# A change to a kernel

A Trainium2 kernel in Tile. Each change is traced through the code before it is run; then its result is given, and at the end why.

## The inputs

From the reference program:

~~~python
kernel_name = 'mk_decoder_preln_d2_seqx_r4_4db693'
~~~

The reference program's inputs, by name, type and shape:

~~~text
x: float32 [8, 256, 256]
ctx_2048: float32 [8, 256, 512]
itok_Bx1_68_817: int32 [8, 1]
L0_attn_Wq: float32 [256, 256]
L0_attn_bq: float32 [256]
L0_attn_Wk: float32 [256, 256]
L0_attn_bk: float32 [256]
L0_attn_Wv: float32 [256, 256]
L0_attn_bv: float32 [256]
L0_attn_Wo: float32 [256, 256]
L0_attn_bo: float32 [256]
L0_xattn_b: float32 [256]
L0_ffn_gate_w: float32 [256, 8]
L0_ffn_experts: float32 [8, 256, 256]
L1_attn_Wq: float32 [256, 256]
L1_attn_Wk: float32 [256, 256]
L1_attn_Wv: float32 [256, 256]
L1_attn_Wo: float32 [256, 256]
L1_xattn_Wq: float32 [256, 1024]
L1_xattn_Wkv: float32 [512, 2048]
L1_xattn_null_kv: float32 [2, 64]
L1_xattn_Wout: float32 [1024, 256]
L1_xattn_ln_scale: float32 [256]
L1_xattn_ln_bias: float32 [256]
L1_ffn_router_DE: float32 [256, 8]
L1_ffn_w1_eDF: float32 [8, 256, 704]
L1_ffn_w3_eDF: float32 [8, 256, 704]
L1_ffn_w2_eFD: float32 [8, 704, 256]
L1_ffn_ws1_DF: float32 [256, 704]
L1_ffn_ws3_DF: float32 [256, 704]
L1_ffn_ws2_FD: float32 [704, 256]
~~~

## The kernel

This version passes the check below. Parts that the changes do not touch are left out, as marked.

~~~python
import math
from contextlib import ExitStack
from functools import partial
import numpy as np
import concourse.bass as bass
import concourse.tile as tile
from concourse import mybir
from concourse._compat import with_exitstack
from concourse.masks import make_identity
F32 = mybir.dt.float32
BF16 = mybir.dt.bfloat16
I32 = mybir.dt.int32
# ... lines 13 to 15 left out
AX = mybir.AxisListType
PSUM = bass.MemoryType.PSUM
DRAM = bass.MemoryType.DRAM
P = 128
B, S, D = 8, 256, 256
NT = B * S // P
H, HD = 16, 16
HP = 32
CTX = 512
XH, XD = 16, 64
E = 8
# ... lines 27 to 30 left out
SLOTS = NT + E - 1
FIRST = 2 * FF
TILES = NT + E // 2
# ... lines 34 to 40 stand in the diff
    keep = ctx.enter_context(tc.tile_pool(name="keep", bufs=1))
    dram = ctx.enter_context(tc.tile_pool(name="dram", bufs=1, space=DRAM))
    odd_i, filled_i, rare_i = (keep.tile([P, 1], I32, name=n) for n in ("odd_i", "filled_i", "rare_i"))
# ... lines 44 to 58 left out
def beyond(ctx: ExitStack, tc: tile.TileContext, out: bass.AP, pos_i, exp_i, xs, packs, yo, stored):
    nc = tc.nc
    one = ctx.enter_context(tc.tile_pool(name="o1", bufs=1))
    work = ctx.enter_context(tc.tile_pool(name="o2", bufs=2))
    mm = ctx.enter_context(tc.tile_pool(name="omm", bufs=2, space=PSUM))
# ... lines 64 to 69 left out
        ps = mm.tile([P, 2, P], F32, tag="tr", name="tr")
# ... lines 71 to 110 left out
    for j in range(NT):
        was, more = (work.tile([P, D], F32, tag=n, name=n, bufs=4) for n in ("was", "more"))
        get = nc.sync.dma_start(was, ov[j])
        for put in stored:
            tc.add_manual_dep(get.ins, put.ins.name, landed, reason="written above")
# ... lines 116 to 126 left out
):
    nc = tc.nc
    const = ctx.enter_context(tc.tile_pool(name="const", bufs=1))
    small = ctx.enter_context(tc.tile_pool(name="small", bufs=4))
# ... lines 131 to 148 left out
    bs = wa.tile([P, 3, D], F32, name="bias")
# ... lines 150 to 172 left out
    nc.vector.tensor_reduce(
        mask2, ident.rearrange("p (g m d) -> p m g d", g=4, m=2), AX.XY, ALU.add
    )
    dens = const.tile([P, 3, NT, H], F32, name="dens")
# ... lines 177 to 179 left out
        to = packs[e, :, : 2 * FIRST].rearrange("p (c f) -> p c f", c=2)
# ... lines 181 to 184 left out
        to, w2 = packs[e, :, 2 * FIRST :].rearrange("p (c d) -> p c d", d=D), a["L1_ffn_w2_eFD"][e]
        nc.sync.dma_start(to[:, :full, :], w2[: full * P].rearrange("(c p) d -> p c d", p=P))
        nc.sync.dma_start(to[:tail, full, :], w2[full * P :])
    def norm_stats(views, eps, pool, tag):
        n = len(views)
        st = pool.tile([P, 2, 6], F32, tag=f"{tag}st", name=f"{tag}st")
        mv = pool.tile([P, 2, 2], F32, tag=f"{tag}mv", name=f"{tag}mv")
        for i, v in enumerate(views):
            nc.vector.bn_stats(st[:, i, :], v)
            nc.vector.bn_aggr(mv[:, i, :], st[:, i, :])
        ve = pool.tile([P, 2], F32, tag=f"{tag}ve", name=f"{tag}ve")
        nc.vector.tensor_scalar(ve[:, :n], mv[:, :n, 1], eps, None, ALU.add)
        rs = pool.tile([P, 2], F32, tag=f"{tag}rs", name=f"{tag}rs")
        nc.gpsimd.tensor_tensor(rs[:, :n], ve[:, :n], mhalf[:, :n], ALU.pow)
        return mv, rs
    def normed(dst, src, mv, rs, i):
        return nc.vector.tensor_scalar(dst, src, mv[:, i, 0:1], rs[:, i : i + 1], ALU.subtract, ALU.mult)
    def layernorm_T(b, work, mm, bufs=2):
        xn = work.tile([P, 2, D], F32, tag="xn", name="xn", bufs=bufs)
        mv, rs = norm_stats([x[:, 2 * b + t, :] for t in range(2)], 1e-5, small, "ln")
        for t in range(2):
            last = normed(xn[:, t, :], x[:, 2 * b + t, :], mv, rs, t)
        return last, transposed(xn, work, mm, "xnT", bufs=bufs)
# ... lines 208 to 212 left out
    def transposed(rows, work, mm, tag, dst=None, bufs=2):
        ps = mm.tile([P, 2, 2 * P], F32, tag="mm", name="tr")
        for t in range(2):
            for c in range(2):
                nc.tensor.transpose(ps[:, c, t * P : (t + 1) * P], rows[:, t, c * P : (c + 1) * P], ident)
        if dst is None:
            dst = work.tile([P, 2, 2 * P], F32, tag=tag, name=tag, bufs=bufs)
        nc.scalar.copy(dst, ps)
        return dst
# ... lines 222 to 224 left out
        engine.memset(t[:, :, :, HD : HD + 1], 1.0)
        return t
    def put_values(engine_copy, v_pad, t, v):
# ... lines 228 to 235 stand in the diff
            self.kT, self.qm, self.v_pad, self.scale, self.causal, self.bias = kT, qm, v_pad, scale, causal, bias
            self.dens, self.exps = dens, {}
            self.attT = work.tile([P, 2, S], F32, tag="attT", name="attT")
# ... lines 239 to 241 left out
        def scores(self, step):
            c, kt, q0 = self.queries(step)
            n = S - q0
            st = scp.tile([P, 4, 2, S], F32, tag="sc", name="st")
            for r in range(4):
                rows = slice(HP * r, HP * r + HP)
# ... lines 248 to 254 stand in the diff
            pTs = []
            for k in range(2):
                pT = work.tile([P, 2, 2, S], F32, tag="pT", name="pT", bufs=4)
                kb = {} if self.bias is None else {"bias": self.bias[:, kt : kt + 1]}
                nc.scalar.activation(
                    pT[:, :, :, :n], st[:, 2 * k : 2 * k + 2, :, :n], AF.Exp, scale=self.scale, **kb
                )
                if self.causal:
                    nc.gpsimd.affine_select(
                        out=pT[:, :, :, :P],
                        in_=pT[:, :, :, :P],
                        compare_op=ALU.is_ge,
                        fill=0.0,
                        base=0,
                        pattern=[[0, 2], [0, 2], [1, P]],
                        channel_multiplier=-1,
                    )
                pTs.append(pT)
            self.exps[step] = pTs
        def values(self, step):
            c, kt, q0 = self.queries(step)
            if kt == 0:
                self.o, self.begun = op.tile([P, 2, S], F32, tag="o", name="o"), {}
            o, pTs = self.o, self.exps.pop(step)
            for m in range(2):
                for j in range(4):
                    made = nc.tensor.matmul(
                        o[HP * j : HP * j + HP, m, q0:],
                        self.v_pad[:, kt, 8 * c + 2 * j + m, :],
                        pTs[j // 2][:, j % 2, m, : S - q0],
# ... lines 285 to 288 left out
                    if kt == 0 and m == 0:
                        self.begun[j] = made
                    else:
                        tc.add_manual_dep(
# ... lines 293 to 300 stand in the diff
        by_q = work.tile([P, 2, n, HP], F32, tag="by_q", name="by_q")
        nc.vector.transpose(by_q.rearrange("p m n w -> p (m n w)"), o.rearrange("p m q -> p (m q)"))
        r = r.rearrange("p (m n) -> p m n", m=2)
        nc.vector.reciprocal(r, by_q[:, :, :, HD])
        both = work.tile([P, n, 2, HD], F32, tag="both", name="att")
        nc.vector.tensor_tensor(
            both.rearrange("p n m d -> p m n d"),
            by_q[:, :, :, :HD],
            r.unsqueeze(3).to_broadcast([P, 2, n, HD]),
            ALU.mult,
        )
        nc.vector.transpose(dst, both.rearrange("p n m d -> p (n m d)"))
    def rotary(qk, t, layer, work):
        qc = work.tile([P, 2 * H, HD], F32, tag="qc", name="qc")
        nc.vector.tensor_tensor(
            qc,
            qk.rearrange("p (h d) -> p h d", d=HD),
            cos[:, t, :].unsqueeze(1).to_broadcast([P, 2 * H, HD]),
            ALU.mult,
        )
        qs = work.tile([P, 2 * H, HD], F32, tag="qs", name="qs")
        if layer == 0:
            of = "p (h i s) -> p s h i"
            src, dst = qk.rearrange(of, s=2, i=HD // 2), qs.rearrange("p h (i s) -> p s h i", s=2)
            sn = sin0[:, t, :].rearrange("p (i s) -> p s i", s=2)
        else:
            of = "p (h s i) -> p s h i"
            src, dst = qk.rearrange(of, s=2, i=HD // 2), qs.rearrange("p h (s i) -> p s h i", s=2)
            sn = sin1[:, t, :].rearrange("p (s i) -> p s i", s=2)
        for s in range(2):
            nc.vector.tensor_tensor(
                dst[:, s],
                src[:, 1 - s],
                sn[:, s, :].unsqueeze(1).to_broadcast([P, 2 * H, HD // 2]),
                ALU.mult,
            )
        return qc.rearrange("p h d -> p (h d)"), qs.rearrange("p h d -> p (h d)")
    class SelfAttention:
        def __init__(self, b, layer, w, wo, bias, v_pad):
            self.b, self.layer, self.w, self.wo, self.bias, self.v_pad = b, layer, w, wo, bias, v_pad
        def load(self):
            if self.layer == 0 and self.b > 1:
# ... lines 343 to 354 stand in the diff
        def projected(self, ps, t, lo, hi):
            for c in range(2):
                product(ps, self.xnT[:, c, bass.ts(t, P)], self.w[:, c, lo:hi], c == 0, c == 1)
        def heads(self, t):
            qk = mm.tile([P, 2 * D], F32, tag="mm", name="qk")
            self.projected(qk, t, 0, 2 * D)
# ... lines 361 to 367 stand in the diff
            put_values(nc.scalar.copy, self.v_pad, t, v[:, :D])
        def begin(self):
            kT = transposed(self.qkr[:, :, D:], work, mm, "kT")
            qps = mm.tile([P, 2, S], F32, tag="mm", name="qps")
            for t in range(2):
# ... lines 373 to 385 stand in the diff
            nc.vector.tensor_tensor(xt, xt, ps, ALU.add)
    kbias = const.tile([P, B, 2], F32, name="kbias")
    mask2a = const.tile([P, B, 2], F32, name="mask2a")
    tokid = const.tile([P, 2], F32, name="tokid")
    def key_tables():
        tok_i = const.tile([P, 2], I32, name="tok_i")
        nc.gpsimd.iota(tok_i, [[P, 2]], base=0, channel_multiplier=1)
        nc.vector.tensor_copy(tokid, tok_i)
        seq = const.tile([P, B], F32, name="seq")
        nc.vector.tensor_copy(seq, seq_i)
        alive = const.tile([P, B], F32, name="alive")
        nc.vector.tensor_scalar(alive, seq, 1.0, None, ALU.is_ge)
        for t in range(2):
            hid = small.tile([P, B], F32, tag="hid", name="hid")
            nc.vector.tensor_scalar(hid, seq, tokid[:, t : t + 1], -1.0e12, ALU.is_le, ALU.mult)
            nc.vector.scalar_tensor_tensor(kbias[:, :, t], hid, keyb[:, t : t + 1], alive, ALU.add, ALU.mult)
        nc.vector.tensor_tensor(
            mask2a,
            mask2.unsqueeze(1).to_broadcast([P, B, 2]),
            alive.unsqueeze(2).to_broadcast([P, B, 2]),
            ALU.mult,
        )
    class CrossAttention:
        def __init__(self, b, v_pad):
            self.b, self.v_pad = b, v_pad
        def load(self):
            self.kT = work.tile([P, 2, S], F32, tag="memk", name="memk")
            nc.sync.dma_start(self.kT, a["ctx_T"][self.b, :D].rearrange("(c p) t -> p c t", p=P))
            self.mem = work.tile([P, 2, D], F32, tag="memv", name="memv")
            nc.sync.dma_start(self.mem, a["ctx_2048"][self.b, :, D:].rearrange("(t p) f -> p t f", p=P))
# ... lines 416 to 427 stand in the diff
            for t in range(2):
                for c in range(2):
                    nc.tensor.transpose(qps[:, c, bass.ts(t, P)], self.xn[:, t, bass.ts(c, P)], ident)
            qm = masked_queries(work, qps, mask2a[:, b, :])
            mine = dens[:, 1, 2 * b : 2 * b + 2]
            self.core = Core(self.kT, qm, self.v_pad, HD**-0.5, False, kbias[:, b, :], mine)
        def out(self):
            b = self.b
            ps = mm.tile([P, 2, D], F32, tag="mm", name="oR")
            for t in range(2):
                for c in range(2):
                    nc.tensor.transpose(ps[:, t, bass.ts(c, P)], self.core.attT[:, c, bass.ts(t, P)], ident)
            xb = x[:, 2 * b : 2 * b + 2, :]
            nc.vector.tensor_tensor(xb, xb, ps, ALU.add)
    first = ExitStack()
    pads = first.enter_context(tc.tile_pool(name="pads", bufs=1))
    padv = [padded_values(pads, f"padv{i}", engine) for i, engine in enumerate((nc.vector, nc.gpsimd))]
    work = first.enter_context(tc.tile_pool(name="aw", bufs=2))
    banks = ExitStack()
    mm = banks.enter_context(tc.tile_pool(name="amm", bufs=3, space=PSUM))
# ... lines 448 to 450 left out
    offset = pads.tile([P, D], F32, name="offset")
    def turn():
        for t in range(2):
            qc, qs = rotary(bs[:, :2, :].rearrange("p i d -> p (i d)"), t, 0, work)
            nc.vector.tensor_tensor(turned[:, t, :], qc, qs, ALU.add)
    def add_up():
        ps = mm.tile([P, 2 * D], F32, tag="mm", name="ps")[:, :D]
        bvw = work.tile([P, 2, P], F32, tag="qc", name="bvw")
        nc.vector.tensor_copy(bvw, bv.unsqueeze(2).to_broadcast([P, 2, P]))
        for c in range(2):
            nc.tensor.matmul(ps, bvw[:, c, :], wo0[:, c, :], start=c == 0, stop=c == 1)
        nc.vector.tensor_tensor(offset, bs[:, 2, :], ps, ALU.add)
    w_exp = ExitStack()
    one = w_exp.enter_context(tc.tile_pool(name="b1", bufs=1, side="right"))
    bwork = w_exp.enter_context(tc.tile_pool(name="b2", bufs=2, side="right"))
# ... lines 466 to 469 left out
    def expert_tables():
# ... lines 471 to 474 left out
        nc.gpsimd.dma_start(xs.rearrange("(s p) d -> p s d", p=P), zero.unsqueeze(1).to_broadcast([P, TILES, D]))
        nc.gpsimd.dma_start(
            ye[COMMON * P :].rearrange("(s p) d -> p s d", p=P), zero.unsqueeze(1).to_broadcast([P, TILES - COMMON, D])
        )
        nc.gpsimd.dma_start(yo.rearrange("(s p) d -> p s d", p=P), zero.unsqueeze(1).to_broadcast([P, TILES - COMMON + 1, D]))
        for e in range(E):
            nc.gpsimd.dma_start(packs[e, FF % P :, 2 * FIRST + FF // P * D :], zero[FF % P :])
    def slot_tables():
        key_i = one.tile([P, E, TOP], I32, name="key_i")
        nc.gpsimd.iota(key_i, [[1, E], [E, TOP]], base=0, channel_multiplier=0)
        key = one.tile([P, S], F32, name="key")
        nc.vector.tensor_copy(key, key_i.rearrange("p e r -> p (e r)"))
        kps = mm.tile([P, 2, 2 * P], F32, tag="mm", name="kps")
        keycol = one.tile([P, 2], F32, name="keycol")
        for h in range(2):
            nc.tensor.transpose(kps[:, h, :P], key[:, bass.ts(h, P)], ident)
        nc.vector.tensor_copy(keycol, kps[:, :, 0])
        for h in range(2):
            nc.vector.tensor_scalar(later[:, h, :], key, keycol[:, h : h + 1], None, ALU.is_gt)
        num_i = one.tile([P, S], I32, name="num_i")
        nc.gpsimd.iota(num_i, [[1, S]], base=0, channel_multiplier=0)
        nc.vector.tensor_copy(num, num_i)
# ... lines 497 to 535 stand in the diff
            nc.tensor.transpose(vps[:, bass.ts(t, P)], gt[:, t].rearrange("p b e -> p (b e)"), ident)
        v = bwork.tile([nb * E, S], F32, tag="v", name="v")
        nc.scalar.copy(v, vps)
        top = bwork.tile([nb * E, 2, TOP], F32, tag="top", name="top")
        place = bwork.tile([nb * E, TOP], U32, tag="place", name="place")
        for r in range(0, TOP, 8):
            nc.vector.max(top[:, 1, r : r + 8], v)
# ... lines 543 to 548 stand in the diff
        idx_row = bwork.tile([P, nb, S], F32, tag="idx_row", name="idx_row")
        nc.sync.dma_start(
            idx_row.rearrange("p b s -> p (b s)"), slots[0:1, :].to_broadcast([P, nb * S])
        )
        by_half = bwork.tile([2 * nb, 2, P], F32, tag="by_half", name="by_half")
        nc.sync.dma_start(by_half, slots.rearrange("k (q s) -> q k s", s=P))
        yield
        cps = mm.tile([P, 2, 2 * nb], F32, tag="mm", name="cps")
        for k in range(2):
            nc.tensor.transpose(cps[:, k, :], by_half[:, k, :], ident[: 2 * nb, : 2 * nb])
        col = bwork.tile([P, 2, 2 * nb], F32, tag="col", name="col")
        nc.vector.tensor_copy(col, cps)
        over = bwork.tile([P, 2 * nb], F32, tag="over", name="over")
        weight = bwork.tile([P, 2 * nb], F32, tag="weight", name="weight")
        apart = mybir.DependencyInfo(mybir.DependencyClass.Sync, mybir.DependencyReason.DATA)
        picks = []
        def picked(b):
            pick = bwork.tile([P, 2, S], F32, tag="pick", name="pick")
            for t in range(2):
                nc.gpsimd.tensor_scalar(pick[:, t, :], idx_row[:, b, :], tokid[:, t : t + 1], None, ALU.is_equal)
            picks.append(pick)
        picked(0)
        yield
        for b in range(nb):
            pick, put = picks[b], bwork.tile([P, 2, S], F32, tag="put", name="put")
            rps = mm.tile([P, 2, S], F32, tag="mm", name="rps")
            for c in range(2):
                for t in range(2):
                    product(rps[:, c, :], xn[:, 2 * b + t, bass.ts(c, P)], pick[:, t, :], t == 0, t == 1)
            rT = bwork.tile([P, 2, S], F32, tag="rT", name="rT")
            rows_made = nc.scalar.copy(rT, rps)
            yield
            y = mm.tile([P, 2, D], F32, tag="mm", name="y")
# ... lines 582 to 591 left out
            for h in range(2):
                q = 2 * b + h
                junk = bwork.tile([P, S], F32, tag="junk", name="junk")
                for made in (
# ... lines 596 to 605 left out
                ):
                    tc.add_manual_dep(made.ins, rows_made.ins.name, apart, reason="one entry's at a time")
# ... lines 608 to 610 left out
            ys = bwork.tile([P, 2, D], F32, tag="ys", name="ys")
# ... lines 612 to 617 left out
            back = mm.tile([P, 2, D], F32, tag="mm", name="back")
# ... lines 619 to 624 left out
    units = []
    for b in range(0, B, 2):
        for i in range(2):
            units.append(SelfAttention(b + i, 0, wqkv0, wo0, (turned, offset), padv[i]))
        for i in range(2):
            units.append(CrossAttention(b + i, padv[i]))
    wqkv1, wo1 = weights("l1_wqkv", 3 * D, None), weights("l1_wo", D, None)
    sin1 = const.tile([P, 2, HD], F32, name="sin1")
    for b in range(B):
        units.append(SelfAttention(b, 1, wqkv1, wo1, None, padv[b % 2]))
    nc8 = XH // 2
    def weights_x():
        w_exp.close()
        wd = ctx.enter_context(tc.tile_pool(name="wd", bufs=1, side="right"))
        wproj = ExitStack()
# ... lines 640 to 658 left out
    def tables_x(wd, wq_x, wout_x, nkrow, nvcol):
        wn = wd.tile([P, 2, 2, XD], F32, name="wn")
        nc.gpsimd.memset(wn, 0.0)
        for k in range(2):
            byk = work.tile([P, XH, XD], F32, tag="pT", name="byk", bufs=4)
            nc.vector.tensor_tensor(
                byk,
                wq_x[:, k, :].rearrange("p (h d) -> p h d", d=XD),
                nkrow.unsqueeze(1).to_broadcast([P, XH, XD]),
                ALU.mult,
            )
            for i in range(2):
                nc.vector.tensor_reduce(
                    wn[:, k, :, HP * i : HP * i + nc8 // 2],
                    byk.rearrange("p (c i g) d -> p i g c d", i=2, g=2)[:, i],
                    AX.X,
# ... lines 675 to 677 left out
        nc.vector.tensor_reduce(own, ident.rearrange("p (g w) -> p g w", g=2), AX.X, ALU.add)
# ... lines 679 to 681 left out
        for c in range(nc8):
            at = HP * (c % 2) + c // 2
            nc.vector.tensor_copy(nvs[:, c, at : at + XD + 1 : XD], own)
        nvw = wd.tile([P, D], F32, name="nvw")
        ps = mm.tile([P, 2, S], F32, tag="mm", name="nvw")
        for c in range(nc8):
            nc.tensor.matmul(ps[:, 0, :], nvs[:, c, :], wout_x[:, c, :], start=c == 0, stop=c == nc8 - 1)
        nc.vector.tensor_copy(nvw, ps[:, 0, :])
        hot = wd.tile([P, nc8, HP], F32, name="hot8")
        nc.gpsimd.memset(hot, 0.0)
# ... lines 692 to 759 stand in the diff
        if n == 2:
            nc.sync.dma_start(wqkv1, a["l1_wqkv"].rearrange("(c p) f -> p c f", p=P))
            nc.sync.dma_start(wo1, a["l1_wo"].rearrange("(c p) f -> p c f", p=P))
            nc.sync.dma_start(sin1, a["sin_halves"].rearrange("(t p) d -> p t d", p=P))
        if n + 2 < len(units):
            units[n + 2].load()
        for k in range(4):
            if k < 3:
# ... lines 768 to 777 stand in the diff
        opening.close()
    wn, nvw, hot8 = tables_x(wd, wq_x, wout_x, nkrow, nvcol)
    order.close()
    for t in range(2):
        units[-1].out(t)
    first.close()
    banks.close()
    banks = ExitStack()
    mm = banks.enter_context(tc.tile_pool(name="xmm", bufs=3, space=PSUM))
# ... lines 787 to 804 left out
    w_s = ExitStack()
# ... lines 806 to 809 left out
    def load_router():
        router = pool_s.tile([P, 2, E], F32, name="router")
        nc.gpsimd.dma_start(router, a["L1_ffn_router_DE"].rearrange("(c p) e -> p c e", p=P))
        shared.update(router=router, xnT=pool_s.tile([P, 2, B * S], F32, name="xnTe"))
# ... lines 814 to 817 left out
    def hidden(mid, first, n, pair, silu):
        for i in range(NFC):
# ... lines 820 to 827 left out
            yield nc.vector.tensor_tensor(mid[:fw, i, :n], sl, h3, ALU.mult)
    def hidden_shared(q, pair, silu):
        def first(h, lo):
            for c in range(2):
                nc.tensor.matmul(
                    h, shared["ws13"][:, c, lo : lo + P], shared["xnT"][:, c, bass.ts(q, 2 * S)], start=c == 0, stop=c == 1
# ... lines 834 to 838 left out
        for dst, p, q in ((t1, b12, b11), (t2, b22, t1), (t3, b22, b12), (t4, b21, t2)):
            nc.vector.tensor_tensor(dst, p, q, ALU.subtract)
        return b11, b21, b22, t4, t1, t2, t3
    def hidden_seven(q, of_w, sx, mm, pair, spare):
        mid, xnT, lo = shared["mid_s"][q % 2], shared["xnT"], 2 * S * q
# ... lines 844 to 851 left out
        def chunks(first, n):
# ... lines 853 to 858 left out
            def product_of(which, bank, fresh):
                for k in range(n):
                    made = nc.tensor.matmul(
# ... lines 862 to 874 left out
            zb = mm.tile([P, 2 * S], F32, tag="mm", name="hz")[:, : n * S]
# ... lines 876 to 915 left out
        ht = mm.tile([P, 2 * S], F32, tag="mm", name="ht")
# ... lines 917 to 925 left out
    def routed_norm(b, work):
        xn = work.tile([P, 2, D], F32, tag="y", name="xne", bufs=1)
        mv, rs = norm_stats([x[:, 2 * b + t, :] for t in range(2)], 1e-5, small, "ln")
# ... lines 929 to 936 left out
        ps = mm.tile([P, 2, D], F32, tag="mm", name="sc")
# ... lines 938 to 964 left out
        nc.gpsimd.memset(tile_of("at", E + 1, 2)[:, 0, :], 0.0)
# ... lines 966 to 982 left out
    def counted():
        hotf = route["hot"].rearrange("p j e -> p (j e)")
        counts = op.tile([P, 2 * NT * E + 1], F32, tag="o", name="counts")
# ... lines 986 to 989 left out
        nc.vector.tensor_copy(route["run"][:, NT // 2 :, :].rearrange("p j e -> p (j e)"), counts[:, :n])
        nc.vector.tensor_copy(route["before"].rearrange("p j e -> p (j e)"), counts[:, n : 2 * n])
        nc.vector.tensor_scalar(route["odd"], counts[:, 2 * n :], P - 0.5, None, ALU.is_lt)
    def null_cross_attention(phase):
        work = phase.enter_context(tc.tile_pool(name="d2", bufs=2))
        wsum = wproj.enter_context(tc.tile_pool(name="wsum", bufs=1, side="right"))
        scale = XD**-0.5
# ... lines 997 to 999 left out
                ps = mm.tile([P, 2, S], F32, tag="mm", name="fm")
# ... lines 1001 to 1082 left out
            zb = mm.tile([P, 2 * S], F32, tag="mm", name=f"{name}z")
# ... lines 1084 to 1100 left out
        def vals(v, ctxT):
            for t in range(2):
                for hh in range(0, XH, 8):
                    ps = mm.tile([P, 8, XD], F32, tag="mm", name="vps")
                    lo = (XH + hh) * XD
                    for cc in range(CTX // P):
                        product(
                            ps.rearrange("p h d -> p (h d)"),
                            ctxT[:, cc, bass.ts(t, P)],
                            wkv_x[:, cc, lo : lo + 8 * XD],
                            cc == 0,
                            cc == CTX // P - 1,
                        )
                    nc.scalar.copy(v[:, t, hh : hh + 8, :], ps)
        def null_key(xnT):
            nps = mm.tile([P, 2, S], F32, tag="mm", name="nps")
# ... lines 1117 to 1121 left out
        def weighted(kT, v, qT):
# ... lines 1123 to 1137 left out
            def sums(c, both):
                for g in range(2):
                    at = XD * g + HP * (c % 2)
# ... lines 1141 to 1157 left out
                o = mm.tile([P, 2, S], F32, tag="mm", name="ox")
# ... lines 1159 to 1175 left out
        def reciprocals(b, den, en):
# ... lines 1177 to 1180 left out
            rs = work.tile([P, nc8, S], F32, tag="rs", name="rs", bufs=1)
            for g in range(2):
                for i in range(2):
                    at = XD * g + HP * i
# ... lines 1185 to 1212 left out
        def outward(b, oT, en):
            y = work.tile([P, 2, D], F32, tag="y", name="yx", bufs=1)
            ps = mm.tile([P, 2, D], F32, tag="mm", name="wo")
# ... lines 1216 to 1221 left out
            mv, rs = norm_stats([y[:, t, :] for t in range(2)], 1e-6, small, "lx")
            for t in range(2):
                xt = x[:, 2 * b + t, :]
# ... lines 1225 to 1236 left out
        _, xnT = layernorm_T(0, work, mm, 1)
# ... lines 1238 to 1247 left out
        order = ExitStack()
        for b in range(B):
# ... lines 1250 to 1253 left out
            if more:
                _, xnT = layernorm_T(b + 1, work, mm, 1)
# ... lines 1256 to 1258 left out
            else:
# ... lines 1260 to 1264 left out
                sums = phase.enter_context(tc.tile_pool(name="sums", bufs=1, side="right"))
# ... lines 1266 to 1306 left out
        with tc.manual_schedule(engines={mybir.EngineType.PE, mybir.EngineType.DVE}):
            for i, _ in enumerate(quarter(1)):
                if i == 0:
                    xn = routed_norm(B - 1, work)
# ... lines 1311 to 1319 left out
    def token_experts(phase):
        one = phase.enter_context(tc.tile_pool(name="e1", bufs=1))
        work = phase.enter_context(tc.tile_pool(name="e2", bufs=2))
        wts = phase.enter_context(tc.tile_pool(name="e3", bufs=4))
        mm = phase.enter_context(tc.tile_pool(name="emm", bufs=4, space=PSUM))
# ... lines 1325 to 1332 left out
            ps = mm.tile([P, 2 * D], F32, tag="mm", name="out")[:, :D]
# ... lines 1334 to 1340 left out
        def joined(q, mid, i):
            xt = x[:, 4 * q + i, :]
            nc.vector.tensor_tensor(xt, xt, outward(mid, ws2, i * P), ALU.add)
# ... lines 1344 to 1349 left out
        order = ExitStack()
        order.enter_context(tc.manual_schedule(engines={mybir.EngineType.PE, mybir.EngineType.DVE}))
# ... lines 1352 to 1355 left out
        run, spare, half = route["run"], route["sums"], NT // 2
        for d in (1, 2, 4, 8):
# ... lines 1358 to 1360 left out
            run, spare = spare, run
# ... lines 1362 to 1374 left out
        at = route["at"]
# ... lines 1376 to 1380 left out
        begin = one.tile([P, 2, E], F32, name="begin")
# ... lines 1382 to 1392 left out
        nc.vector.tensor_tensor(place, rank_in, route["before"], ALU.add)
# ... lines 1394 to 1446 left out
        def rows(t):
            xr = work.tile([P, D], F32, tag="xr", name="xr", bufs=4)
            get = nc.gpsimd.dma_start(xr, xs[bass.ts(t, P), :])
            for put in puts:
                tc.add_manual_dep(get.ins, put.ins.name, landed, reason="a tile's rows come from any token")
            return xr
# ... lines 1453 to 1467 left out
            ps = mm.tile([P, 2, 2 * P], F32, tag="mm", name="xrp")
# ... lines 1469 to 1486 left out
            ps = mm.tile([P, 2 * D], F32, tag="mm", name="out")[:, :D]
# ... lines 1488 to 1521 left out
        with tc.manual_schedule(engines={mybir.EngineType.PE, mybir.EngineType.SP}):
# ... lines 1523 to 1526 left out
        with tc.manual_schedule(engines={mybir.EngineType.PE}):
# ... lines 1528 to 1537 left out
        with tc.issue_after(last.ins), tc.manual_schedule(engines={mybir.EngineType.DVE}):
# ... lines 1539 to 1553 left out
def general(ctx: ExitStack, tc: tile.TileContext, a: dict, out: bass.AP):
    nc = tc.nc
    const = ctx.enter_context(tc.tile_pool(name="const", bufs=1))
    small = ctx.enter_context(tc.tile_pool(name="small", bufs=4))
# ... lines 1558 to 1626 left out
    def norm_stats(views, eps, pool, tag):
        n = len(views)
        st = pool.tile([P, 2, 6], F32, tag=f"{tag}st", name=f"{tag}st")
        mv = pool.tile([P, 2, 2], F32, tag=f"{tag}mv", name=f"{tag}mv")
        for i, v in enumerate(views):
            nc.vector.bn_stats(st[:, i, :], v)
            nc.vector.bn_aggr(mv[:, i, :], st[:, i, :])
        ve = pool.tile([P, 2], F32, tag=f"{tag}ve", name=f"{tag}ve")
        nc.vector.tensor_scalar(ve[:, :n], mv[:, :n, 1], eps, None, ALU.add)
        rs = pool.tile([P, 2], F32, tag=f"{tag}rs", name=f"{tag}rs")
        nc.gpsimd.tensor_tensor(rs[:, :n], ve[:, :n], mhalf[:, :n], ALU.pow)
        return mv, rs
    def normed(dst, src, mv, rs, i):
        nc.vector.tensor_scalar(dst, src, mv[:, i, 0:1], rs[:, i : i + 1], ALU.subtract, ALU.mult)
    def layernorm_T(b, work, mm):
        xn = work.tile([P, 2, D], F32, tag="xn", name="xn")
        mv, rs = norm_stats([x[:, 2 * b + t, :] for t in range(2)], 1e-5, small, "ln")
# ... lines 1644 to 1646 left out
    def transposed(rows, work, mm, tag, dst=None):
        ps = mm.tile([P, 2, 2 * P], F32, tag="mm", name="tr")
        for t in range(2):
            for c in range(2):
                nc.tensor.transpose(ps[:, c, t * P : (t + 1) * P], rows[:, t, c * P : (c + 1) * P], ident)
        if dst is None:
            dst = work.tile([P, 2, 2 * P], F32, tag=tag, name=tag)
        nc.scalar.copy(dst, ps)
        return dst
# ... lines 1656 to 1664 left out
        ps = ps_pool.tile([P, 4, P], F32, tag="mm", name="hT")
# ... lines 1666 to 1669 left out
    def attention(pad, shift, v_aug, scale, causal, pools):
        work, mm, smp, stp, op = pools
# ... lines 1672 to 1702 left out
        q0 = P if causal else 0
        n = 2 * S - q0
        def scores(h):
            c, rows = h // 4, slice(HP * (h % 4), HP * (h % 4) + shift + 1)
            st = stp.tile([P, 2 * S], F32, tag="st", name="st")
            pT = work.tile([P, 2 * S], F32, tag="pT", name="pT", bufs=4)
            nc.tensor.matmul(st[:, :S], kT[rows, c, :P], qT[rows, c, :], start=True, stop=not causal)
            if causal:
                nc.tensor.matmul(st[:, :P], identb, mask_kq, start=False, stop=True)
            nc.tensor.matmul(st[:, S:n], kT[rows, c, P:], qT[rows, c, q0:], start=True, stop=not causal)
            if causal:
                nc.tensor.matmul(st[:, S:n], identb, mask_kq, start=False, stop=True)
            nc.scalar.activation(pT[:, :n], st[:, :n], AF.Exp, scale=scale)
            return pT
        def values(h, pT):
            for t in range(2):
                tiles = range(t + 1) if causal else range(2)
                for kt in tiles:
                    at = kt * S + t * P - (q0 if kt else 0)
# ... lines 1722 to 1739 left out
    def self_attention(b, layer, w, wo, bias, pad, pools):
        work, mm = pools[:2]
        _, xnT = layernorm_T(b, work, mm)
        v_aug = work.tile([P, 2, H, HD + 1], F32, tag="v_aug", name="v_aug")
        nc.gpsimd.memset(v_aug[:, :, :, HD : HD + 1], 1.0)
        for t in range(2):
# ... lines 1746 to 1753 left out
            qk = mm.tile([P, 2 * D], F32, tag="mm", name="qk")
            projected(qk, 0, 2 * D)
            v = mm.tile([P, 2 * D], F32, tag="mm", name="v")
            projected(v[:, :D], 2 * D, 3 * D)
            nc.scalar.copy(v_aug[:, t, :, :HD], v[:, :D].rearrange("p (h d) -> p h d", d=HD))
            qc = work.tile([P, 2 * H, HD], F32, tag="qc", name="qc")
# ... lines 1760 to 1765 left out
            qs = work.tile([P, 2 * H, HD], F32, tag="qs", name="qs")
# ... lines 1767 to 1786 left out
        attT = transposed(att, work, mm, "attT")
        for t in range(2):
            ps = mm.tile([P, 2 * D], F32, tag="mm", name="ao")[:, :D]
# ... lines 1790 to 1808 left out
    def cross_attention(b, pad, pools):
        work, mm = pools[:2]
# ... lines 1811 to 1814 left out
        mv, rs = norm_stats([x[:, 2 * b + t, :] for t in range(2)], 1e-5, small, "ln")
        for t in range(2):
            heads = mem[:, t, :].rearrange("p (s h d) -> p s h d", s=2, d=HD)
# ... lines 1818 to 1834 left out
    with ExitStack() as phase:
        pads = phase.enter_context(tc.tile_pool(name="pads0", bufs=1))
# ... lines 1837 to 1850 left out
    def chosen_experts(phase):
        one = phase.enter_context(tc.tile_pool(name="b1", bufs=1))
        work = phase.enter_context(tc.tile_pool(name="b2", bufs=2))
        mm = phase.enter_context(tc.tile_pool(name="bmm", bufs=2, space=PSUM))
        acc = phase.enter_context(tc.tile_pool(name="bacc", bufs=2, space=PSUM))
        yps = phase.enter_context(tc.tile_pool(name="by", bufs=2, space=PSUM))
        sums = phase.enter_context(tc.tile_pool(name="bs", bufs=2, space=PSUM))
        xn = one.tile([P, NT, D], F32, name="xnb")
        lg = sums.tile([P, NT, E], F32, tag="sum", name="lg")
        for b in range(B):
            mv, rs = norm_stats([x[:, 2 * b + t, :] for t in range(2)], 1e-5, small, "ln")
            for t in range(2):
                normed(xn[:, 2 * b + t, :], x[:, 2 * b + t, :], mv, rs, t)
            xnT = transposed(xn[:, 2 * b : 2 * b + 2, :], work, mm, "xnT")
# ... lines 1865 to 1871 left out
        gt = one.tile([P, 2, B, E], F32, name="gt")
        for it in range(8):
            cs = sums.tile([P, B, E], F32, tag="sum", name="cs")
            for t in range(2):
                nc.tensor.matmul(cs, ones, g[:, :, t, :], start=t == 0, stop=t == 1)
            rc = work.tile([P, B, E], F32, tag="rc", name="rc")
            nc.vector.reciprocal(rc, cs)
            nc.vector.tensor_tensor(g, g, rc.unsqueeze(2).to_broadcast([P, B, 2, E]), ALU.mult)
            rsum = work.tile([P, B, 2], F32, tag="rsum", name="rsum")
            nc.vector.tensor_reduce(rsum, g, AX.X, ALU.add)
            rr = work.tile([P, B, 2], F32, tag="rr", name="rr")
# ... lines 1883 to 1913 left out
        key = one.tile([P, S], F32, name="key")
        nc.vector.tensor_copy(key, key_i.rearrange("p e r -> p (e r)"))
        kps = mm.tile([P, 2, 2 * P], F32, tag="mm", name="kps")
# ... lines 1917 to 1949 left out
            rps = mm.tile([P, 2, S], F32, tag="mm", name="rps")
# ... lines 1951 to 1979 left out
    with ExitStack() as phase:
        pads = phase.enter_context(tc.tile_pool(name="pads1", bufs=1))
# ... lines 1982 to 1988 left out
        work = phase.enter_context(tc.tile_pool(name="d2", bufs=2))
        mm = phase.enter_context(tc.tile_pool(name="dmm", bufs=2, space=PSUM))
        smp = phase.enter_context(tc.tile_pool(name="dsm", bufs=2, space=PSUM))
        stp = phase.enter_context(tc.tile_pool(name="dst", bufs=2, space=PSUM))
# ... lines 1993 to 2044 left out
                    ps = mm.tile([P, 2, S], F32, tag="mm", name="fm")
# ... lines 2046 to 2061 left out
                    ps = mm.tile([P, 8, XD], F32, tag="mm", name="vps")
# ... lines 2063 to 2077 left out
                ns = mm.tile([P, 2 * S], F32, tag="mm", name="ns")[:, :XH]
# ... lines 2079 to 2092 left out
            tps = mm.tile([P, 4 * S], BF16, tag="mm", name="tps")
# ... lines 2094 to 2098 left out
            nps = mm.tile([P, 2 * S], F32, tag="mm", name="nps")[:, :S]
# ... lines 2100 to 2146 left out
                ops = mm.tile([P, 2 * S], F32, tag="mm", name="ops")[:, :S]
# ... lines 2148 to 2152 left out
                ps = mm.tile([P, 2 * D], F32, tag="mm", name="wo")[:, :D]
# ... lines 2154 to 2166 left out
    def token_experts(phase):
        one = phase.enter_context(tc.tile_pool(name="e1", bufs=1))
        work = phase.enter_context(tc.tile_pool(name="e2", bufs=2))
        wts = phase.enter_context(tc.tile_pool(name="e3", bufs=2))
        mm = phase.enter_context(tc.tile_pool(name="emm", bufs=2, space=PSUM))
        hp = phase.enter_context(tc.tile_pool(name="eh", bufs=2, space=PSUM))
        sums = phase.enter_context(tc.tile_pool(name="es", bufs=1, space=PSUM))
# ... lines 2174 to 2188 left out
        xn = one.tile([P, NT, D], F32, name="xne")
        xnT = one.tile([P, 2, B * S], F32, name="xnTe")
# ... lines 2191 to 2225 left out
        counts = sums.tile([P, 2, NT, E], F32, tag="count", name="counts")
        count, before = counts[:, 0], counts[:, 1]
        nc.tensor.matmul(count.rearrange("p j e -> p (j e)"), ones, hotf, start=True, stop=True)
        nc.tensor.matmul(before.rearrange("p j e -> p (j e)"), lower, hotf, start=True, stop=True)
        run = one.tile([P, NT + 1, E], F32, name="run")
# ... lines 2231 to 2360 left out
~~~

## The check

Each version is built for the chip and then run in the instruction-level simulator with its race detector on. The run must end, and the outputs must be finite and agree with the reference within bounds. A version can fail by a data race, a semaphore race, a deadlock, NaN or inf, wrong values, a read of memory that it has not written, or a refusal by the build. The simulator fills memory that was never written with NaN and refuses most reads of bytes that still belong to an earlier tile. Tile gives a tile its slot at its first write; tiles of one tag take their slots in the order in which the code first writes them, while other ready work may be reordered; a deadlock over slots is found when the kernel is built.

## Change 1, to the kernel above

~~~diff
--- before.py
+++ after.py
@@ -34,7 +34,7 @@
 COMMON = NT + 1
 PAIRED = NT - E // 2
 NEG = -1.0e30
-SOON = 60
+PINNED = {mybir.EngineType.PE, mybir.EngineType.DVE, mybir.EngineType.Activation}
 @with_exitstack
 def decoder(ctx: ExitStack, tc: tile.TileContext, a: dict, out: bass.AP):
     nc = tc.nc
@@ -228,8 +228,8 @@
         engine_copy(v_pad[:, t, :, :HD], v.rearrange("p (h d) -> p h d", d=HD))
     def masked_queries(work, ps, masks):
         qm = work.tile([P, 2, 2, S], F32, tag="qm", name="qm")
-        nc.vector.tensor_scalar(qm[:, :, 0, :], ps, masks[:, 0:1], None, ALU.mult)
-        nc.scalar.activation(qm[:, :, 1, :], ps, AF.Copy, scale=masks[:, 1:2])
+        nc.vector.tensor_scalar(qm[:, 0], ps, masks[:, 0:1], None, ALU.mult)
+        nc.scalar.activation(qm[:, 1], ps, AF.Copy, scale=masks[:, 1:2])
         return qm
     class Core:
         def __init__(self, kT, qm, v_pad, scale, causal, bias, dens):
@@ -248,7 +248,7 @@
                 nc.tensor.matmul(
                     st[:, r, :, :n],
                     self.kT[rows, c, bass.ts(kt, P)],
-                    self.qm[rows, c, :, q0:],
+                    self.qm[rows, :, c, q0:],
                     start=True,
                     stop=True,
                 )
@@ -293,8 +293,7 @@
                             made.ins, self.begun[j].ins.name, after, reason="it clears the bank's marks"
                         )
             if kt:
-                with tc.high_priority(offset=SOON):
-                    divided_T(self.attT[:, c, :], o, self.dens[:, c, :])
+                divided_T(self.attT[:, c, :], o, self.dens[:, c, :])
     after = mybir.DependencyInfo(mybir.DependencyClass.NoSync, mybir.DependencyReason.DATA)
     def divided_T(dst, o, r):
         n = S // HP
@@ -343,12 +342,12 @@
                 load_x(self.b)
             if self.layer == 1:
                 pack(self.b)
+        def stats(self):
+            self.mv, self.rs = norm_stats([x[:, 2 * self.b + t, :] for t in range(2)], 1e-5, small, "ln")
         def norm(self):
-            with tc.high_priority(offset=SOON):
-                self.xn = work.tile([P, 2, D], F32, tag="xn", name="xn")
-                mv, rs = norm_stats([x[:, 2 * self.b + t, :] for t in range(2)], 1e-5, small, "ln")
-                for t in range(2):
-                    self.head = normed(self.xn[:, t, :], x[:, 2 * self.b + t, :], mv, rs, t)
+            self.xn = work.tile([P, 2, D], F32, tag="xn", name="xn")
+            for t in range(2):
+                self.head = normed(self.xn[:, t, :], x[:, 2 * self.b + t, :], self.mv, self.rs, t)
         def rows(self):
             self.xnT = transposed(self.xn, work, mm, "xnT")
             self.qkr = work.tile([P, 2, 2 * D], F32, tag="qkr", name="qkr")
@@ -361,7 +360,11 @@
             qc, qs = rotary(qk, t, self.layer, work)
             if self.bias is not None:
                 nc.gpsimd.tensor_tensor(qc, qc, self.bias[0][:, t, :], ALU.add)
-            (nc.vector if t else nc.gpsimd).tensor_tensor(self.qkr[:, t, :], qc, qs, ALU.add)
+            if not t:
+                nc.gpsimd.tensor_tensor(self.qkr[:, t, :], qc, qs, ALU.add)
+            self.parts = qc, qs
+        def joined(self):
+            nc.vector.tensor_tensor(self.qkr[:, 1, :], *self.parts, ALU.add)
         def vals(self, t):
             v = mm.tile([P, 2 * D], F32, tag="mm", name="v")
             self.projected(v[:, :D], t, 2 * D, 3 * D)
@@ -373,13 +376,15 @@
                 for c in range(2):
                     nc.tensor.transpose(qps[:, c, bass.ts(t, P)], self.qkr[:, t, bass.ts(c, P)], ident)
             qm = masked_queries(work, qps, mask2)
+            if self.bias is not None:
+                for t in range(2):
+                    xt = x[:, 2 * self.b + t, :]
+                    nc.gpsimd.tensor_tensor(xt, xt, self.bias[1], ALU.add)
             mine = dens[:, 2 * self.layer, 2 * self.b : 2 * self.b + 2]
             self.core = Core(kT, qm, self.v_pad, 1.0 / math.sqrt(HD), self.layer == 1, None, mine)
         def out(self, t):
             b, attT = self.b, self.core.attT
             xt = x[:, 2 * b + t, :]
-            if self.bias is not None:
-                nc.gpsimd.tensor_tensor(xt, xt, self.bias[1], ALU.add)
             ps = mm.tile([P, 2 * D], F32, tag="mm", name="ao")[:, :D]
             for c in range(2):
                 product(ps, attT[:, c, bass.ts(t, P)], self.wo[:, c, :], c == 0, c == 1)
@@ -416,12 +421,12 @@
         def vals(self):
             for t in range(2):
                 put_values(nc.gpsimd.tensor_copy, self.v_pad, t, self.mem[:, t, :])
+        def stats(self):
+            self.mv, self.rs = norm_stats([x[:, 2 * self.b + t, :] for t in range(2)], 1e-5, small, "ln")
         def norm(self):
-            with tc.high_priority(offset=SOON):
-                self.xn = work.tile([P, 2, D], F32, tag="xn", name="xnx")
-                mv, rs = norm_stats([x[:, 2 * self.b + t, :] for t in range(2)], 1e-5, small, "ln")
-                for t in range(2):
-                    normed(self.xn[:, t, :], x[:, 2 * self.b + t, :], mv, rs, t)
+            self.xn = work.tile([P, 2, D], F32, tag="xn", name="xnx")
+            for t in range(2):
+                normed(self.xn[:, t, :], x[:, 2 * self.b + t, :], self.mv, self.rs, t)
         def begin(self):
             b = self.b
             qps = mm.tile([P, 2, S], F32, tag="mm", name="qpsx")
@@ -497,39 +502,35 @@
     def chosen_experts(b0, nb):
         xn = bwork.tile([P, 2 * nb, D], F32, tag="xnb", name="xnb")
         g = bwork.tile([P, nb, 2, E], F32, tag="g", name="g")
-        def normed_rows(b):
-            with tc.high_priority(offset=SOON):
-                mv, rs = norm_stats([x[:, 2 * (b0 + b) + t, :] for t in range(2)], 1e-5, small, "ln")
-                for t in range(2):
-                    normed(xn[:, 2 * b + t, :], x[:, 2 * (b0 + b) + t, :], mv, rs, t)
-        normed_rows(0)
-        yield
         for b in range(nb):
-            xnT = transposed(xn[:, 2 * b : 2 * b + 2, :], work, mm, "xnT")
+            mv, rs = norm_stats([x[:, 2 * (b0 + b) + t, :] for t in range(2)], 1e-5, small, "ln")
+            yield
+            for t in range(2):
+                normed(xn[:, 2 * b + t, :], x[:, 2 * (b0 + b) + t, :], mv, rs, t)
+            yield
+        for b in range(nb):
+            xnT = transposed(xn[:, 2 * b : 2 * b + 2, :], bwork, mm, "xnbT")
             yield
             lg = mm.tile([P, 2, D], F32, tag="mm", name="lg")
             for t in range(2):
                 for c in range(2):
                     product(lg[:, t, :E], xnT[:, c, bass.ts(t, P)], gate[:, c, :], c == 0, c == 1)
             nc.vector.tensor_scalar(g[:, b], lg[:, :, :E], 1e-6, None, ALU.max)
-            if b + 1 < nb:
-                normed_rows(b + 1)
             yield
         gt = bwork.tile([P, 2, nb, E], F32, tag="gt", name="gt")
         for it in range(8):
             cs = mm.tile([P, nb, E], F32, tag="mm", name="cs")
             for t in range(2):
                 product(cs, ones, g[:, :, t, :], t == 0, t == 1)
-            with tc.high_priority(offset=SOON):
-                rc = bwork.tile([P, nb, E], F32, tag="rc", name="rc")
-                nc.vector.reciprocal(rc, cs)
-                nc.vector.tensor_tensor(g, g, rc.unsqueeze(2).to_broadcast([P, nb, 2, E]), ALU.mult)
-                rsum = bwork.tile([P, nb, 2], F32, tag="rsum", name="rsum")
-                nc.vector.tensor_reduce(rsum, g, AX.X, ALU.add)
-                rr = bwork.tile([P, nb, 2], F32, tag="rr", name="rr")
-                nc.vector.reciprocal(rr, rsum)
-                dst = gt.rearrange("p t b e -> p b t e") if it == 7 else g
-                nc.vector.tensor_tensor(dst, g, rr.unsqueeze(3).to_broadcast([P, nb, 2, E]), ALU.mult)
+            rc = bwork.tile([P, nb, E], F32, tag="rc", name="rc")
+            nc.vector.reciprocal(rc, cs)
+            nc.vector.tensor_tensor(g, g, rc.unsqueeze(2).to_broadcast([P, nb, 2, E]), ALU.mult)
+            rsum = bwork.tile([P, nb, 2], F32, tag="rsum", name="rsum")
+            nc.vector.tensor_reduce(rsum, g, AX.X, ALU.add)
+            rr = bwork.tile([P, nb, 2], F32, tag="rr", name="rr")
+            nc.vector.reciprocal(rr, rsum)
+            dst = gt.rearrange("p t b e -> p b t e") if it == 7 else g
+            nc.vector.tensor_tensor(dst, g, rr.unsqueeze(3).to_broadcast([P, nb, 2, E]), ALU.mult)
             yield
         vps = mm.tile([nb * E, S], F32, tag="mm", name="vps")
         for t in range(2):
@@ -543,6 +544,7 @@
             nc.vector.max_index(place[:, r : r + 8], top[:, 1, r : r + 8], v)
             if r + 8 < TOP:
                 nc.vector.match_replace(v, top[:, 1, r : r + 8], v, NEG)
+                yield
         nc.vector.tensor_copy(top[:, 0, :], place)
         slots = dram.tile([2, nb * S], F32, name=f"slots{b0}")
         nc.sync.dma_start(slots.rearrange("k (q r) -> q k r", r=TOP), top)
@@ -692,68 +694,74 @@
         for i in range(2):
             nc.gpsimd.memset(hot.rearrange("p c w -> p (c w)")[:, HP * i : nc8 * HP : 2 * HP + 1], 1.0)
         return wn, nvw, hot
-    sides = {(n, k): [] for n in range(len(units)) for k in range(4)}
-    def beside(n, k, *made):
-        if n >= 0:
-            sides[n, k] += made
-    ex = [chosen_experts(2 * i, 2) for i in range(B // 2)]
-    def experts_at(i, n, *counts):
-        for k, m in enumerate(counts):
-            beside(n, k, *[lambda: next(ex[i], None)] * m)
+    plan = {}
+    def beside(n, k, at, *made):
+        plan.setdefault((n, k), []).append((at, made))
+    def run(n, k, early):
+        for at, made in sorted(plan.get((n, k), ()), key=lambda p: p[0]):
+            if (at == EARLY) == early:
+                for one_made in made:
+                    one_made()
+    EARLY = 0
     for n, u in enumerate(units):
         if u.__class__ is SelfAttention:
-            beside(n - 2, 2, u.norm)
-            beside(n - 1, 0, partial(u.heads, 0), partial(u.heads, 1))
-            beside(n - 1, 1, partial(u.vals, 0), partial(u.vals, 1))
-            beside(n - 1, 2, u.begin)
-            beside(n - 2, 3, u.rows)
-            if u.layer:
-                beside(n + 1, 2, partial(u.out, 0)) if n + 1 < len(units) else None
-                beside(n + 1, 3, partial(u.out, 1)) if n + 1 < len(units) else None
-            else:
-                beside(n + 1, 0, partial(u.out, 0), partial(u.out, 1))
-    for n, u in enumerate(units):
-        if u.__class__ is CrossAttention:
-            beside(n - 1, 0, u.norm)
-            beside(n - 1, 1, u.vals)
-            beside(n - 1, 2, u.begin)
-            beside(n + 1, 0 if n == 15 else 2, u.out)
-    beside(0, 1, add_up)
-    beside(3, 3, slot_tables)
-    for i in range(3):
-        n = 4 * i + 5
-        experts_at(i, n, 2, 2, 1, 1)
-        experts_at(i, n + 1, *((1, 2, 2, 2) if i == 2 else (1, 1, 1, 1)))
-        experts_at(i, n + 2, *((0, 1, 0, 0) if i == 2 else (0, 1, 1, 1)))
-        if i < 2:
-            experts_at(i, n + 3, 1, 0, 0, 1)
-            experts_at(i, n + 4, 0, 1, 1, 1)
-            experts_at(i, n + 5, 0, 1, 1, 1)
+            beside(n - 2, 1, 80, u.stats)
+            beside(n - 2, 2, EARLY, u.norm)
+            beside(n - 2, 2, 30, u.rows)
+            beside(n - 2, 3, 30, partial(u.heads, 0))
+            beside(n - 1, 0, 30, partial(u.heads, 1))
+            beside(n - 1, 1, 20, u.joined)
+            beside(n - 1, 1, 30, partial(u.vals, 0))
+            beside(n - 1, 1, 60, u.begin)
+            beside(*((n, 0, 40) if u.layer else (n - 1, 2, 30) if n % 4 else (n - 1, 3, 40)), partial(u.vals, 1))
+            for t in range(2):
+                beside(n + 1, *((2 + t, 40) if u.layer else (0, 20 + t)), partial(u.out, t))
         else:
-            experts_at(i, n + 3, 1, 1, 1, 1)
-            experts_at(i, n + 4, 0, 1, 1, 1)
-    experts_at(3, 16, 1, 1, 1, 1)
-    experts_at(3, 17, 1, 2, 2, 2)
-    experts_at(3, 18, 1, 1, 1, 0)
-    experts_at(3, 19, 0, 1, 1, 2)
-    experts_at(3, 20, 1, 2, 0, 0)
-    units[0].norm()
-    opening = ExitStack()
-    opening.enter_context(tc.issue_after(units[0].head.ins))
-    turn()
-    order = ExitStack()
-    order.enter_context(tc.manual_schedule(engines={mybir.EngineType.PE}))
-    units[0].rows()
-    for t in range(2):
-        units[0].heads(t)
-        units[0].vals(t)
-    units[1].norm()
+            beside(n - 1, 0, 80, u.stats, u.vals)
+            beside(n - 1, 1, EARLY, u.norm)
+            beside(n - 1, 1, 60, u.begin)
+            beside(n + 1, *((2, 40) if n % 4 == 2 else (0, 20)), u.out)
+    beside(0, 2, 40, add_up)
+    beside(3, 3, 50, slot_tables)
+    begun = (-1, 3, 80), (0, 0, EARLY), (0, 0, 80), (0, 1, EARLY)
+    pieces = begun + (
+        (0, 3, 40), (1, 0, 70), (1, 2, 40), (1, 3, 40),
+        (2, 0, 70), (2, 1, 45), (2, 2, 10), (2, 2, 70), (2, 3, 70), (3, 0, 70), (3, 1, 45), (3, 2, 70),
+        (3, 3, 10), (4, 0, EARLY), (4, 0, 85), (4, 1, EARLY),
+        (4, 2, 70), (4, 3, 10), (5, 1, 10), (5, 2, 15), (5, 3, 10), (6, 1, 10), (6, 2, 15),
+    )
+    sooner = pieces[:-6] + ((4, 3, 35), (5, 0, 50), (5, 1, 35), (5, 2, 50), (5, 3, 50), (6, 0, 50))
+    soonest = begun + (
+        (0, 1, 65), (0, 2, 35), (0, 2, 50), (0, 3, 50),
+        (1, 0, 45), (1, 1, 10), (1, 1, 70), (1, 2, 70), (1, 3, 35), (1, 3, 70), (2, 0, 35), (2, 0, 70),
+        (2, 1, 10), (2, 2, EARLY), (2, 2, 85), (2, 3, EARLY),
+        (3, 0, 70), (3, 1, 10), (3, 2, 35), (3, 3, 35), (3, 3, 50), (4, 0, 50), (4, 1, 10),
+    )
+    ex = [chosen_experts(2 * i, 2) for i in range(B // 2)]
+    for i, made in enumerate(ex):
+        for n, k, at in (pieces, pieces, sooner, soonest)[i]:
+            beside(4 * i + 4 + n, k, at, partial(next, made, None))
     for u in units[:2]:
-        u.load()
-    key_tables()
-    units[0].begin()
-    units[1].rows()
-    units[0].core.scores(0)
+        u.stats()
+        u.norm()
+        if u is units[0]:
+            opening = ExitStack()
+            opening.enter_context(tc.issue_after(u.head.ins))
+            turn()
+            order = ExitStack()
+            order.enter_context(tc.manual_schedule(engines=PINNED))
+        u.rows()
+        u.heads(0)
+        if u is units[0]:
+            u.vals(0)
+            u.heads(1)
+            u.joined()
+            u.vals(1)
+            for v in units[:2]:
+                v.load()
+            key_tables()
+            u.begin()
+            u.core.scores(0)
     for n, u in enumerate(units):
         if n == 1:
             expert_tables()
@@ -768,10 +776,10 @@
                 u.core.scores(k + 1)
             elif n + 1 < len(units):
                 units[n + 1].core.scores(0)
+            run(n, k, True)
             u.core.values(k)
-            for made in sides[n, k]:
-                made()
-            if (n, k) == (20, 3):
+            run(n, k, False)
+            if (n, k) == (20, 1):
                 for left in ex:
                     assert next(left, None) is None
                 wd, ctxs, wproj, wkv_x, wq_x, wout_x, nkrow, nvcol, lns, lnb = weights_x()
~~~

### Trace

1. The hunks, in order.
- `SOON` goes and `PINNED` (PE, DVE, Activation) comes.
- `masked_queries`: the `qm` layout becomes [P, m, c, S]; the `scores` read of it follows.
- `values`: priority removed round `divided_T`.
- `SelfAttention`: `stats` split from `norm`, so `mv`/`rs` (tags `lnmv`, `lnrs`, pool `small`, 4 slots) outlive one call.
- `heads`: the DVE sum for t=1 moves to a new `joined`, holding `qc`, `qs` (pool `aw`, 2 slots).
- `begin`/`out`: the GpSimd add of `self.bias[1]` into `x` moves from `out` to `begin`.
- `CrossAttention`: `stats` split.
- `chosen_experts`: norms first, new tag `xnbT` in `bwork`, an extra yield in the top-k loop.
- Driver: `plan`, `run`, `pieces`, new opening, PE/DVE/ACT pinned, the assert moved to (20, 1).

2. `qm`. The writes `qm[:, 0]` and `qm[:, 1]` each take `ps` of [P, 2, S], so index 1 is m and index 2 is c. The read `self.qm[rows, :, c, q0:]` gives [32, m, n], which matches `st[:, r, :, :n]`. All 2·2·S elements are written. Writer and reader agree.

3. `stats`/`norm`. Does any trip overwrite `mv` before it is read? For self unit n, `stats` is at (n-2, 1, 80) and `norm` at (n-2, 2, EARLY). For a cross unit they are at (n-1, 0, 80) and (n-1, 1, EARLY). Expert statistics likewise come one step ahead of their `normed`. Two sets outstanding at (4i+4, 0, 80) fit the 4 slots. Values of `x` for the cross statistics: unit n-2's `out` is at (n-1, 0, 20+t), before 80. Nothing is lost here.

4. `joined`. `heads(1)` at (n-1, 0, 30) makes `qc`, `qs`; `joined` at (n-1, 1, 20) reads them. The next `heads(0)` is at the earliest unit n+1's, at (n-1, 3, 30). `begin`, which reads `qkr[:, 1]`, is at (n-1, 1, 60). Unit 0 runs `heads(0)`, `heads(1)`, `joined` inline, and its `begin` follows. Unit 1 gets `heads(0)` in the opening and the rest from plan entries at (0, ·). The keys with n = -1 never run, and the opening covers each of them for units 0 and 1.

5. `v_pad`. For layer 1 `vals(1)` sits at (n, 0, 40), after `values(0)`. If step k takes kt = k % 2 (the body of `queries` is left out), the t=1 half is first read at step 1, so it is in time. `padv[b % 2]` was last read by unit n-2, ending at (n-2, 3), before `vals(0)` at (n-1, 1, 30).

6. The moved bias add. The new lines in `begin` are:
`xt = x[:, 2 * self.b + t, :]` and `nc.gpsimd.tensor_tensor(xt, xt, self.bias[1], ALU.add)`.
Layer 0 units carry `(turned, offset)`, so `self.bias[1]` is `offset`. Who writes `offset` before the first such read?
The tile is made by `offset = pads.tile([P, D], F32, name="offset")`. Its printed writer is in `add_up`: `nc.vector.tensor_tensor(offset, bs[:, 2, :], ps, ALU.add)`. `add_up` is only entered by `beside(0, 2, 40, add_up)`.

7. First trips by hand.
- Opening, `u is units[0]`: `turn()` writes `turned`, not `offset`. Then `rows`, `heads`, `vals`, `joined`, loads, `key_tables()` (which writes `kbias`, `mask2a`, `tokid` and others, not `offset`), then `u.begin()`. Layer 0 has `self.bias` not None, so GpSimd reads `offset` [128, 256] twice, for t=0 and t=1.
- Trip (0, 1): unit 1's `begin` at 60 reads `offset` twice more.
- Trip (0, 2): at 40, `add_up` writes `offset` for the first time.
Four reads therefore precede the write in program order.

8. Could the order be rescued? Tile draws its dependencies from the order in which the code writes the accesses, so the reads have no earlier write to wait on; the later write can only be held behind them. `pads` has bufs=1 and the tile gets its slot at its first write, which has not happened. Could a left-out line fill `offset`? The lines left out just before its definition come before the name exists; every line from the opening to `u.begin()` is printed in the diff apart from callee bodies. `load` shows `load_x` and `pack`; neither is given `offset`. In the old code the add stood in `out`, run at trip (1, 0), and `add_up` ran at (0, 1), so the pair was ordered. The move broke that order. This is a finding.

9. Does the unit's own use of `x` survive the move? `begin` follows `norm` in every trip and precedes `out` at (n+1, 0), and the bias is added once per unit. The placement is right for all layer 0 units from 4 on, where `offset` exists; only units 0 and 1 are hit.

10. Expert pieces. TOP is 32, from `key_i` [P, E, TOP] viewed as S = 256 columns, so the top-k loop adds 3 yields. Norms now give 4 yields in place of 1. The total rises by 6, from 21 calls to 27. Counts: `pieces` 4+4+8+4+7 = 27; `sooner` 21+6 = 27; `soonest` 4+4+8+4+7 = 27. Experts 3 end at (20, 1, 10), before unit 22's `stats` at (20, 1, 80). Their first statistics at (4i+3, 3, 80) follow the cross `out` at (4i+3, 2, 40). Generator i+2 starts after generator i ends (relative 7,3 against 6,2), so two `bwork` slots per tag suffice. Counts agree.

11. Pinning DVE and ACT. Each `pT` pair is released by `values(k)`, written before `scores(k+2)`; `mm` tiles in printed helpers are evacuated in the same call. Space for `xnbT` is 2 × 2 KiB per partition; the pool total cannot be formed. No cycle shows in the printed lines, though most of lines 582 to 624 are hidden.

12. Weighing. The read of `offset` before `add_up` occurs on every schedule, in the opening. It should be met first as a read of a tile that has never been written, either when Tile handles the unplaced tile or when the simulator reads NaN bytes into `x`. The forecast is a read of unwritten memory, with NaN or a build refusal as the nearest other labels for the same fault.

Verdict before the run: it reads memory that it has not written, or goes out of bounds (chance of passing: 4 in 100).

### Result

The version read memory that it had not written, or went out of bounds.

~~~text
RuntimeError: Attempt to read data for sbuf tensor offset_138 (id: 32) accessed memory that's uninitialized
~~~

## Trying a fix

Steps 6 to 8 of the trace found this fault: `offset_138` is the tile `offset`, read by unit 0's bias add in `begin` before `add_up` writes it. A repair that keeps the add there must supply that write ahead of the opening's first `begin`.

~~~diff
--- before.py
+++ after.py
@@ -722,5 +722,4 @@
             beside(n - 1, 1, 60, u.begin)
             beside(n + 1, *((2, 40) if n % 4 == 2 else (0, 20)), u.out)
-    beside(0, 2, 40, add_up)
     beside(3, 3, 50, slot_tables)
     begun = (-1, 3, 80), (0, 0, EARLY), (0, 0, 80), (0, 1, EARLY)
@@ -761,4 +760,5 @@
                 v.load()
             key_tables()
+            add_up()
             u.begin()
             u.core.scores(0)
~~~

`offset` is now written once, before unit 0's `begin` and unit 1's at (0, 1, 60). The printed driver lines between the new call and the old place fill none of `bv`, `bs`, `wo0`, so these are likely ready. `bvw` takes a `qc` slot after `joined` has read the last pair, and the `mm` tile is evacuated in the same call. The remaining risk is a second fault in the pinned order, the `xnbT` space or the left-out lines. Chance of passing: 86 in 100.

The patched version passed the check.

The run confirms that `offset` is written before all four adds, and that `bv`, `bs` and `wo0`, whose fills the forecast guessed at in left-out lines, are ready by then; the patched version was not run on a chip. The patch cures the fault. It gives up `add_up` beside unit 0's step 2: PE now runs its two matmuls before `begin`'s transposes. Moving the adds of units 0 and 1 behind `add_up` at (0, 2, 40), but still ahead of the cross statistics of the same rows at (1, 0, 80) and (2, 0, 80), would by the code also order the pair.

## Why change 1 failed

The rule comes from the code and the message: Tile's dependencies follow the written order, so a read written before its producer has nothing to wait for. On a chip (not run) the code would add stale bytes into `x` for the first two units, which harms the result.

The trace in hindsight. Steps 6 to 8 decided it and hold. Step 3 is false in "Two sets outstanding at (4i+4, 0, 80)": cross statistics are made at (4i+1, 0, 80) and (4i+2, 0, 80), and self statistics at a step 1, so the expert's set is the only one made there; the fit in 4 slots stands. Step 10's 27 calls per list and the rise of 6 recount correctly. Step 8 relied on callee bodies being without a write of `offset`; the message settles that. Step 12's doubt between a read error, NaN and a build refusal is settled for the read error. Step 11 rests partly on left-out lines; the patched version's pass shows no deadlock there under the check.

To carry over. When a read or the write that feeds it is moved among methods that a schedule table calls, take the first units, including those run inline before the table, and check that the write of each operand, whether in the table or inline, comes earlier in written order.
